# A change to a kernel

A Trainium2 kernel in raw Bass. Each change is traced through the code before it is run; then its result is given, and at the end why.

## The inputs

The reference program's inputs, by name, type and shape:

~~~text
r_bottom_output: float32 [512, 128]
ids: int32 [512, 26]
tbl_0: float32 [125000, 128]
tbl_1: float32 [1000, 128]
tbl_2: float32 [1000, 128]
tbl_3: float32 [1000, 128]
tbl_4: float32 [1250, 128]
tbl_5: float32 [1000, 128]
tbl_6: float32 [12500, 128]
tbl_7: float32 [1000, 128]
tbl_8: float32 [12500, 128]
tbl_9: float32 [1250, 128]
tbl_10: float32 [1250, 128]
tbl_11: float32 [1250, 128]
tbl_12: float32 [12500, 128]
tbl_13: float32 [12500, 128]
tbl_14: float32 [12500, 128]
tbl_15: float32 [12500, 128]
tbl_16: float32 [1000, 128]
tbl_17: float32 [1250, 128]
tbl_18: float32 [1000, 128]
tbl_19: float32 [1000, 128]
tbl_20: float32 [1000, 128]
tbl_21: float32 [12500, 128]
tbl_22: float32 [1000, 128]
tbl_23: float32 [12500, 128]
tbl_24: float32 [1250, 128]
tbl_25: float32 [1250, 128]
W_top1: float32 [479, 512]
b_top1: float32 [512]
W_top2: float32 [512, 256]
b_top2: float32 [256]
W_top3: float32 [256, 1]
~~~

## The kernel

This version passes the check below.

~~~python
import concourse.bass as bass
from concourse import mybir
from contextlib import ExitStack
P = 128
B = 512
T = B // P
D = 128
NF = 27
FP = 32
NJ = 4
Q = P // NJ
HALF = NF // 2 + 1
NBLK = 3
H1, H2 = 512, 256
C1, C2 = H1 // P, H2 // P
ONEHOT = [1, 2, 3, 5, 7, 16, 18, 19, 20, 22, 24]
GATHER = [f for f in range(26) if f not in ONEHOT]
NO = len(ONEHOT)
NG = len(GATHER)
CUT = NBLK * 4
TURN_SLOTS = [*range(1, CUT), *range(HALF, HALF + NG + 1 - CUT)]
HOT_SLOTS = [CUT, CUT + 1, NF - 2, NF - 1, *range(HALF + NG + 1 - CUT, NF - 2)]
SLOTS = [0] + [None] * (NF - 1)
for _n, _s in enumerate(TURN_SLOTS):
    SLOTS[_s] = GATHER[_n] + 1
for _n, _s in enumerate(HOT_SLOTS):
    SLOTS[_s] = ONEHOT[_n] + 1
ROWS = [*range(NF), CUT, CUT + 1, NF - 1, NF - 1, CUT + 1]
PAIR_ROWS = {0: [(CUT, 2, (0, 1)), (NF, 2, (0, 1)), (NF + 4, 1, (1,))], 1: [(NF - 2, 2, (0, 1)), (NF + 2, 2, (1, 1))]}
COPIES = {1: (0, 0), 2: (0, 1), 3: (1, 0), 4: (0, 2), 6: (1, 1)}
OP = 125
ORS = [8] * 10 + [10]
OR = max(ORS)
HALF_OF = [r // 2 for r in ORS]
BEFORE = [sum(ORS[:i]) for i in range(NO + 1)]
NPAIRS = (NO + 1) // 2
TB = 4
_cuts = [0, TB, 2 * TB, CUT - 1, NG - 1, NG]
BATCHES = list(zip(_cuts[:-1], _cuts[1:]))
NBT = len(BATCHES)
PACE = {4 + 3 * n: ("hot", n) for n in range(1, NO + 1)}
PACE.update({42: ("gram", 1), 43: ("gram", 2), 45: ("gram", 3), 47: ("gram", 4), 49: ("l1", 1), 51: ("l1", 2),
             53: ("l2", 1), 54: ("gram", 5), 56: ("l1", 3), 58: ("l1", 4)})
NBANK = 2
NTBL = 3
NPAIR = 3
WARM = 20
GH = 16
NH = Q // GH
GB = GH // 2
GW = HALF
def steps():
    hot = [("hot", i) for i in range(NO)]
    turn = [[("turn", t, n) for n in range(NBT)] for t in range(T)]
    gram = [[("gram", t, h) for h in range(NH)] for t in range(T)]
    l1 = [[("l1", t, g) for g in range(2)] for t in range(T)]
    l2 = [[("l2", t, m) for m in range(C2)] for t in range(T)]
    merge, l3 = ([(layer, t) for t in range(T)] for layer in ("merge", "l3"))
    early = turn[0] + turn[1]
    out = hot[:3]
    for n, x in enumerate(hot[3:]):
        out += early[n:n + 1] + [x]
    out += early[NO - 3:]
    out += [gram[0][0], turn[2][0], gram[0][1], merge[0], gram[1][0], turn[2][1], turn[2][2], gram[1][1], merge[1]]
    out += [l1[0][0], turn[2][3], l1[0][1], turn[2][4], ("bottom", 1), *l2[0], gram[2][0], l3[0]]
    out += [l1[1][0], turn[3][0], l1[1][1], gram[2][1], merge[2], turn[3][1], *l2[1], turn[3][2], ("bottom", 2), l3[1]]
    out += [l1[2][0], turn[3][3], l1[2][1], turn[3][4], ("bottom", 3)]
    return out + [*gram[3], merge[3], ("rest", T - 1), *l2[2], ("last", T - 1), l3[2], *l2[3], l3[3]]
STEPS = steps()
L1_ENDS = [("l1", t, 1) for t in range(T - 1)] + [("last", T - 1)]
TURNS = [x for x in STEPS if x[0] == "turn"]
TAKERS = ["act" if x[1] < 2 or x[2] != 3 else "dve" for x in TURNS]
def column(s, row):
    if row < NF:
        c = s if s < row < s + HALF else s + HALF
        return c if c != row else None
    if row < NF + 3:
        return s if ROWS[row] == NF - 1 else s + HALF
    if s == 0:
        return CUT
    return CUT + 1 if s == 1 and ROWS[row] == NF - 1 else None
def pair_place():
    places = []
    for a in range(4):
        for b in range(NBLK):
            for row in range(FP):
                c = column(4 * b + a, row)
                if c is not None:
                    i, j = sorted((SLOTS[ROWS[row]], SLOTS[c]))
                    places.append((FP * a + row, b, i * NF - i * (i + 1) // 2 + j - i - 1))
    return places
def tower(nc, bottom, ids, ids_t, tbls, hot_tbls, w1p, w1b, w2, small, out):
    fp32, fp32r, bf16, i32 = (mybir.dt.float32, mybir.dt.float32r, mybir.dt.bfloat16, mybir.dt.int32)
    ALU = mybir.AluOpType
    ACT = mybir.ActivationFunctionType
    ctx = ExitStack()
    with ctx:
        def sb(name, shape, dt=fp32):
            return ctx.enter_context(nc.sbuf_tensor(name, shape, dt))
        def ps(name, shape):
            return ctx.enter_context(nc.psum_tensor(name, shape, fp32))
        def sem(name):
            return ctx.enter_context(nc.semaphore(name))
        ident = sb("ident", [P, P])
        ids_sb = sb("ids_sb", [P, T, 26], i32)
        emb = sb("emb", [P, 2, NG, D])
        bot_sb = sb("bot_sb", [P, T, P])
        embT = sb("embT", [P, T, Q, NJ, FP])
        z_sb = sb("z_sb", [P, 2, 2, NBLK + 1, NJ, Q])
        place_i = sb("place_i", [P, NBLK + 1, NJ, Q], i32)
        far = sb("far", [P, NBLK, NJ, Q])
        row_no = sb("row_no", [P, NJ, Q])
        main_row = sb("main_row", [P, 1])
        other = sb("other", [P, NBLK, NJ, Q], i32)
        corner = sb("corner", [P, NJ, Q], i32)
        w1p_sb = sb("w1p_sb", [P, NBLK, H1])
        w1b_sb = sb("w1b_sb", [P, H1])
        w2_sb = sb("w2_sb", [P, C1, H2])
        small_sb = sb("small_sb", [P, C1 + 2 * C2])
        b1_sb = small_sb[:, 0:C1]
        b2_sb = small_sb[:, C1:C1 + C2]
        w3_sb = small_sb[:, C1 + C2:]
        h1_sb = sb("h1_sb", [P, C1, P])
        h2_sb = sb("h2_sb", [P, C2, P])
        y_sb = sb("y_sb", [P, T])
        warm_sb = sb("warm_sb", [P, B], bf16)
        row_i = sb("row_i", [P, 2, OR], i32)
        row_f = sb("row_f", [P, 2, OR])
        tbl_sb = sb("tbl_sb", [P, NTBL, OR, D])
        upper_sb = sb("upper_sb", [P, 2, OR, D], fp32r)
        lower_sb = sb("lower_sb", [P, 2, OR, D], fp32r)
        ids_bc = sb("ids_bc", [P, NTBL, 2, B], i32)
        hot = sb("hot", [P, 2, OR, B], fp32r)
        turn_ps = [ps(f"turn_ps{i}", [P, TB * P]) for i in range(NBANK)]
        gram_ps = [ps(f"gram_ps{h}", [P, 2, B]) for h in range(NH)]
        mlp_ps = ps("mlp_ps", [P, 2, B])
        pair_ps = [*gram_ps, mlp_ps]
        h1_pair = [mlp_ps[:, c // 2, c % 2 * P:(c % 2 + 1) * P] for c in range(C1)]
        h1_last = [mlp_ps[:, 0, 0:P], turn_ps[0][:, 0:P], turn_ps[1][:, 0:P], gram_ps[0][:, 0, 0:P]]
        h2_pair = [mlp_ps[:, 1, m * P:(m + 1) * P] for m in range(C2)]
        h2_last = [mlp_ps[:, m, 0:P] for m in range(C2)]
        y_ps = mlp_ps[:, 1, 3 * P:3 * P + 1]
        ids_in = sem("ids_in")
        bottom_in = sem("bottom_in")
        bottom_out = sem("bottom_out")
        w1_in, w2_in, small_in = sem("w1_in"), sem("w2_in"), sem("small_in")
        tbl_in = [sem(f"tbl_in{i}") for i in range(NTBL)]
        first_in = sem("first_in")
        idbc_in = [sem(f"idbc_in{i}") for i in range(NTBL)]
        gathered = [[sem(f"gathered{t}_{n}") for n in range(NBT)] for t in range(T)]
        const_set = sem("const_set")
        ident_zero = sem("ident_zero")
        place_set = sem("place_set")
        row_ready = sem("row_ready")
        less_ready = sem("less_ready")
        upper_ready = sem("upper_ready")
        lower_ready = sem("lower_ready")
        hot_ready = sem("hot_ready")
        warm_ready = sem("warm_ready")
        place_ready = sem("place_ready")
        other_ready = sem("other_ready")
        merged = sem("merged")
        z_rest_ready = sem("z_rest_ready")
        z0_ready = sem("z0_ready")
        turn_done = sem("turn_done")
        hot_done = sem("hot_done")
        hot_out = [sem(f"hot_out{n}") for n in range(NPAIR)]
        turn_out = {"act": sem("turn_out_act"), "dve": sem("turn_out_dve")}
        gram_done = sem("gram_done")
        gram_out = {"act": sem("gram_out_act"), "dve": sem("gram_out_dve")}
        l1_done, l2_done, l3_done = sem("l1_done"), sem("l2_done"), sem("l3_done")
        h1_ready = {"act": sem("h1_act"), "dve": sem("h1_dve")}
        h2_ready = sem("h2_ready")
        y_out = sem("y_out")
        stored = sem("stored")
        block = ctx.enter_context(nc.Block())
        def wait_copied(eng, bank, whole=True):
            n = len(range(bank, NPAIRS, NPAIR))
            eng.wait_ge(hot_out[bank], n + (whole and (NPAIRS - 1) % NPAIR == bank))
        def wait_turned(eng, u):
            e = TAKERS[u]
            eng.wait_ge(turn_out[e], sum(TAKERS[v] == e for v in range(u + 1)))
        def wait_features(eng, t):
            last = TURNS.index(("turn", t, NBT - 1))
            for e in ("act", "dve"):
                n = sum(TAKERS[v] == e for v in range(last + 1))
                if n:
                    eng.wait_ge(turn_out[e], n)
            if t == 0:
                for bank in range(NPAIR):
                    wait_copied(eng, bank, whole=False)
                eng.wait_ge(bottom_out, 1)
        def take_turn(eng, copy, x):
            u = TURNS.index(x)
            s0, s1 = BATCHES[x[2]]
            eng.wait_ge(turn_done, u + 1)
            src = turn_ps[u % NBANK][:, 0:(s1 - s0) * P].rearrange("p (s j q) -> p j q s", s=s1 - s0, j=NJ)
            first = TURN_SLOTS[s0]
            dst = embT[:, x[1], :, :, first:first + s1 - s0].rearrange("p q j s -> p j q s")
            copy(dst, src).then_inc(turn_out[TAKERS[u]], 1)
        def take_gram(eng, copy, t, h, quadrants, who):
            eng.wait_ge(gram_done, t * NH + h + 1)
            if h == 0 and t >= 2:
                eng.wait_ge(l1_done, 2 * (t - 1))
            for j in quadrants:
                for a in range(4):
                    nb = NBLK + (a < 2)
                    own = gram_ps[h][FP * j:FP * (j + 1), :, j % 2 * 2 * GW + a:]
                    own = bass.AP(own.tensor, own.offset, [own.ap[0], [GW, 2], [4, nb], [B, 2], [4 * GW, GB]])
                    dst = z_sb[FP * a:FP * (a + 1), t % 2, :, 0:nb, j, h * GH:(h + 1) * GH]
                    last = copy(dst.rearrange("p w b (k q) -> p w b k q", k=2), own)
            last.then_inc(gram_out[who], 1)
        def merge(dve, t):
            for e in ("act", "dve"):
                dve.wait_ge(gram_out[e], NH * (t + 1))
            part = z_sb[:, t % 2]
            nc.vector.copy_predicated(part[:, 0, 1:NBLK], other[:, 1:NBLK], part[:, 1, 1:NBLK])\
                .then_inc(z_rest_ready, 1)
            nc.vector.copy_predicated(part[:, 0, 0], other[:, 0], part[:, 1, 0]).then_inc(merged, 1)
            dve.wait_ge(merged, t + 1)
            nc.vector.copy_predicated(part[0:2 * FP, 0, 0], corner[0:2 * FP], part[0:2 * FP, 0, NBLK])\
                .then_inc(z0_ready, 1)
        def place_masks(dve):
            dve.wait_ge(place_set, 1)
            for a in range(4):
                quad = slice(FP * a, FP * (a + 1))
                nc.vector.tensor_scalar(far[quad], place_i[quad, 0:NBLK], float(-FP * a - a - HALF // 2), None,
                                        ALU.add).then_inc(place_ready, 1)
                nc.vector.tensor_scalar(row_no[quad], place_i[quad, 0], float(-FP * a), None, ALU.add)\
                    .then_inc(place_ready, 1)
            dve.wait_ge(place_ready, 8)
            nc.vector.tensor_tensor(far[:], far[:], far[:], ALU.mult).then_inc(place_ready, 1)
            nc.vector.tensor_scalar(main_row[:], row_no[:, 0, 0:1], NF + 1.5, None, ALU.is_lt).then_inc(place_ready, 1)
            nc.vector.tensor_scalar(corner[:], row_no[:], NF + 2.5, None, ALU.is_gt)
            dve.wait_ge(place_ready, 10)
            nc.vector.tensor_scalar(other[:], far[:], float((HALF // 2 - 1) ** 2) + 0.5, main_row[:, 0:1],
                                    ALU.is_gt, ALU.mult).then_inc(other_ready, 1)
            dve.wait_ge(other_ready, 1)
        def relu(eng, who, out, src, bias):
            if who == "act":
                return nc.scalar.activation(out, src, ACT.Relu, bias=bias)
            return nc.vector.tensor_scalar(out, src, bias, 0.0, ALU.add, ALU.max)
        def h1_place(t):
            return h1_pair if t < T - 1 else h1_last
        def h1_taker(t, c):
            return ("act", "dve")[c // 2 if t < T - 1 else c % 2]
        def layer1_out(eng, who, t):
            if t == 0:
                eng.wait_ge(small_in, 16)
            for c in range(C1):
                if h1_taker(t, c) == who:
                    eng.wait_ge(l1_done, 2 * t + (c // 2 if t < T - 1 else c) + 1)
                    relu(eng, who, h1_sb[:, c, :], h1_place(t)[c], b1_sb[:, c:c + 1]).then_inc(h1_ready[who], 1)
        def layer2_out(eng, who, t):
            place = h2_pair if t < T - 1 else h2_last
            for m in range(C2):
                if who == ("act" if t < T - 1 or m == 0 else "dve"):
                    eng.wait_ge(l2_done, t + 1 if t < T - 1 else t + m + 1)
                    relu(eng, who, h2_sb[:, m, :], place[m], b2_sb[:, m:m + 1]).then_inc(h2_ready, 1)
        @block.sync
        def _(sp):
            def load_rows(a, r0, r1, table, landed):
                sp.dma_start(tbl_sb[:, a, r0:r1, :], table[:, r0:r1, :]).then_inc(landed, 16)
            def load_table(i):
                a = i % NTBL
                if i >= NTBL:
                    sp.wait_ge(lower_ready, 2 * (i - NTBL + 1))
                sp.dma_start(ids_bc[:, a, 0, :], ids_t[i:i + 1, :].to_broadcast([P, B])).then_inc(idbc_in[a], 16)
                table = hot_tbls[:, BEFORE[i]:BEFORE[i + 1], :]
                if i == 0:
                    load_rows(a, 0, HALF_OF[0], table, first_in)
                    load_rows(a, HALF_OF[0], ORS[0], table, tbl_in[a])
                else:
                    load_rows(a, 0, ORS[i], table, tbl_in[a])
            sp.dma_start(ids_sb[:], ids.rearrange("(p t) f -> p t f", p=P)).then_inc(ids_in, 16)
            load_table(0)
            load_table(1)
            for i in range(2, 5):
                load_table(i)
            sp.dma_start(bot_sb[:], bottom.rearrange("d (t n) -> d t n", t=T)).then_inc(bottom_in, 16)
            for i in range(5, NO):
                load_table(i)
            sp.dma_start(w1p_sb[:], w1p).then_inc(w1_in, 16)
            sp.dma_start(w1b_sb[:], w1b).then_inc(w1_in, 16)
            sp.dma_start(w2_sb[:], w2.rearrange("(k p) n -> p k n", p=P)).then_inc(w2_in, 16)
            sp.dma_start(small_sb[:], small).then_inc(small_in, 16)
            sp.wait_ge(y_out, T)
            sp.dma_start(out.rearrange("(p t) o -> p (t o)", t=T), y_sb[:]).then_inc(stored, 16)
            sp.wait_ge(stored, 16)
        @block.gpsimd
        def _(pool):
            pool.memset(ident[:], 0.0).then_inc(ident_zero, 1)
            pool.iota(row_i[:, 0], pattern=[[1, OR]], base=0, channel_multiplier=ORS[0]).then_inc(const_set, 1)
            pool.iota(row_i[:, 1], pattern=[[1, OR]], base=0, channel_multiplier=OR).then_inc(const_set, 1)
            pool.iota(place_i[:], pattern=[[-4, NBLK + 1], [0, NJ], [0, Q]], base=0,
                      channel_multiplier=1).then_inc(place_set, 1)
            pool.wait_ge(ident_zero, 1)
            pool.affine_select(out=ident[:], in_=ident[:], compare_op=ALU.not_equal, fill=1.0, base=0,
                               pattern=[[-1, P]], channel_multiplier=1).then_inc(const_set, 1)
            pool.wait_ge(ids_in, 16)
            for t in range(T):
                for n, (s0, s1) in enumerate(BATCHES):
                    if t >= 2:
                        pool.wait_ge(turn_done, TURNS.index(("turn", t - 2, n)) + 1)
                    for s in range(s0, s1):
                        f = GATHER[s]
                        if t * NG + s in PACE:
                            stage, n_done = PACE[t * NG + s]
                            pool.wait_ge({"hot": hot_done, "gram": gram_done, "l1": l1_done, "l2": l2_done}[stage],
                                         n_done)
                        pool.indirect_dma_start(emb[:, t % 2, s, :], None, tbls[f],
                                                bass.IndirectOffsetOnAxis(ids_sb[:, t, f:f + 1], 0))\
                            .then_inc(gathered[t][n], 16)
        @block.scalar
        def _(act):
            def less_one(i):
                a = i % NTBL
                act.wait_ge(idbc_in[a], 16 * (i // NTBL + 1))
                if i >= NTBL:
                    act.wait_ge(hot_ready, BEFORE[i - NTBL + 1])
                nc.scalar.activation(ids_bc[0:OP, a, 1, :], ids_bc[0:OP, a, 0, :], ACT.Copy, bias=-1.0)\
                    .then_inc(less_ready, 1)
            def upper_part(i):
                b, a = i % 2, i % NTBL
                if i >= 2:
                    act.wait_ge(hot_done, i - 1)
                    act.wait_ge(lower_ready, 2 * (i - 1))
                n = HALF_OF[i]
                for r in (0, n):
                    if i == 0 and r == 0:
                        act.wait_ge(first_in, 16)
                    else:
                        act.wait_ge(tbl_in[a], 16 * (i // NTBL + 1))
                    nc.scalar.copy(upper_sb[0:OP, b, r:r + n], tbl_sb[0:OP, a, r:r + n])\
                        .then_inc(upper_ready, 1)
            def pair_out(k, part):
                act.wait_ge(hot_done, min(2 * k + 2, NO))
                pair = pair_ps[k % NPAIR]
                own = [(HOT_SLOTS[2 * k], 2, (0, 1)) if 2 * k + 1 < NO else (HOT_SLOTS[2 * k], 1, (0,))]
                rows = PAIR_ROWS.get(k, own)
                row, n, of = rows[part]
                for tiles in ([slice(0, T)] if k < NPAIRS - 1 else [slice(0, 1), slice(1, T)]):
                    nt = tiles.stop - tiles.start
                    if n == 1 or of[0] == of[1]:
                        src = pair[:, of[0]:of[0] + 1].to_broadcast([P, n, B]) if n > 1 else pair[:, of[0]:of[0] + 1]
                    else:
                        src = pair[:]
                    last = nc.scalar.copy(
                        embT[:, tiles, :, :, row:row + n].rearrange("p t q j s -> p t j q s"),
                        src[:, :, tiles.start * P:tiles.stop * P].rearrange("p s (t j q) -> p t j q s", t=nt, j=NJ))
                    if part == len(rows) - 1:
                        last.then_inc(hot_out[k % NPAIR], 1)
            less_one(0)
            upper_part(0)
            less_one(1)
            for x in STEPS:
                if x[0] == "hot" and x[1] + 1 < NO:
                    upper_part(x[1] + 1)
                if x[0] == "hot":
                    i = x[1]
                    if i + 2 < NO:
                        less_one(i + 2)
                    if i in COPIES:
                        pair_out(*COPIES[i])
                    elif i % 2 == 1 or i == NO - 1:
                        pair_out(i // 2, 0)
                    if i == 8:
                        act.wait_ge(bottom_in, 16)
                        nc.scalar.copy(embT[:, :, :, :, 0].rearrange("p t q j -> p t j q"),
                                       bot_sb[:].rearrange("p t (j q) -> p t j q", j=NJ)).then_inc(bottom_out, 1)
                elif x[0] == "turn" and TAKERS[TURNS.index(x)] == "act":
                    take_turn(act, nc.scalar.copy, x)
                elif x[0] == "gram":
                    take_gram(act, nc.scalar.copy, x[1], x[2], (2, 3), "act")
                elif x in L1_ENDS:
                    layer1_out(act, "act", x[1])
                elif x[0] == "l2" and x[2] == C2 - 1:
                    layer2_out(act, "act", x[1])
                elif x[0] == "l3":
                    t = x[1]
                    act.wait_ge(l3_done, t + 1)
                    nc.scalar.copy(y_sb[:, t:t + 1], y_ps).then_inc(y_out, 1)
        @block.vector
        def _(dve):
            nc.vector.memset(warm_sb[:], 0.0).then_inc(warm_ready, 1)
            dve.wait_ge(const_set, 2)
            nc.vector.tensor_copy(row_f[:], row_i[:]).then_inc(row_ready, 1)
            dve.wait_ge(row_ready, 1)
            for i in range(NO):
                b, a = i % 2, i % NTBL
                dve.wait_ge(idbc_in[a], 16 * (i // NTBL + 1))
                if i >= 2:
                    dve.wait_ge(hot_done, i - 1)
                rows = row_f[:, int(ORS[i] == OR)]
                single = HALF_OF[0] if i == 0 else 0
                for r in range(single):
                    nc.vector.tensor_scalar(hot[0:OP, b, r, :], ids_bc[0:OP, a, 0, :], rows[0:OP, r:r + 1],
                                            None, ALU.is_equal).then_inc(hot_ready, 1)
                dve.wait_ge(less_ready, i + 1)
                for r in range(single, ORS[i], 2):
                    nc.vector.tensor_scalar(hot[0:OP, b, r:r + 2, :], ids_bc[0:OP, a, :, :], rows[0:OP, r:r + 1],
                                            None, ALU.is_equal).then_inc(hot_ready, 2)
                dve.wait_ge(upper_ready, 2 * (i + 1))
                step = HALF_OF[i] if i < 2 else ORS[i]
                for r in range(0, ORS[i], step):
                    nc.vector.tensor_tensor(lower_sb[0:OP, b, r:r + step], tbl_sb[0:OP, a, r:r + step],
                                            upper_sb[0:OP, b, r:r + step].bitcast(fp32),
                                            ALU.subtract).then_inc(lower_ready, step // HALF_OF[i])
            place_masks(dve)
            for x in STEPS:
                if x[0] == "turn" and TAKERS[TURNS.index(x)] == "dve":
                    take_turn(dve, nc.vector.tensor_copy, x)
                elif x[0] == "gram":
                    t = x[1]
                    h = x[2]
                    take_gram(dve, nc.vector.tensor_copy, t, h, (0, 1), "dve")
                elif x[0] == "merge":
                    merge(dve, x[1])
                elif x in L1_ENDS:
                    layer1_out(dve, "dve", x[1])
                elif x[0] == "l2" and x[2] == C2 - 1:
                    layer2_out(dve, "dve", x[1])
        @block.tensor
        def _(pe):
            pe.wait_ge(warm_ready, 1)
            for _ in range(WARM):
                nc.tensor.matmul(turn_ps[0][:], warm_sb[:, 0:P], warm_sb[:], start=True, stop=True)
            def hot_table(i):
                b, bank = i % 2, pair_ps[i // 2 % NPAIR][:, i % 2]
                if i // 2 >= NPAIR:
                    pe.wait_ge(hot_out[i // 2 % NPAIR], i // 2 // NPAIR)
                n = HALF_OF[i]
                for r in range(ORS[i]):
                    if r % n == 0:
                        pe.wait_ge(upper_ready, 2 * i + r // n + 1)
                    pe.wait_ge(hot_ready, BEFORE[i] + r + 1)
                    nc.tensor.matmul(bank, upper_sb[0:OP, b, r, :], hot[0:OP, b, r, :],
                                     start=(r == 0), stop=False)
                for r in range(ORS[i]):
                    if r % n == 0:
                        pe.wait_ge(lower_ready, 2 * i + r // n + 1)
                    last = nc.tensor.matmul(bank, lower_sb[0:OP, b, r, :], hot[0:OP, b, r, :],
                                            start=False, stop=(r == ORS[i] - 1))
                last.then_inc(hot_done, 1)
            def transposes(t, n):
                s0, s1 = BATCHES[n]
                u = TURNS.index(("turn", t, n))
                if n == 0 and t == 0:
                    pe.wait_ge(const_set, 3)
                pe.wait_ge(gathered[t][n], 16 * (s1 - s0))
                if u >= NBANK:
                    wait_turned(pe, u - NBANK)
                for s in range(s0, s1):
                    last = nc.tensor.transpose(turn_ps[u % NBANK][:, (s - s0) * P:(s - s0 + 1) * P],
                                               emb[:, t % 2, s, :], ident[:])
                last.then_inc(turn_done, 1)
            def gram(t, h):
                if h == 0:
                    wait_features(pe, t)
                if t == 0 and h == 1:
                    wait_copied(pe, 1)
                if t == 1 and h == 0:
                    wait_copied(pe, (NPAIRS - 1) % NPAIR)
                if t > 0:
                    for who in ("act", "dve"):
                        pe.wait_ge(gram_out[who], (t - 1) * NH + h + 1)
                n = 1 if h == 0 or 0 < t < T - 1 else 2
                for q in range(GH):
                    for j in range(0, NJ, n):
                        own = embT[:, t, h * GH + q, j:j + n, :]
                        windows = bass.AP(own.tensor, own.offset, [own.ap[0], [FP, n], [HALF, 2], [1, GW]])
                        place = (q % GB * 2 + j % 2) * 2 * GW
                        out = gram_ps[h][FP * j:FP * (j + n), q // GB, place:place + n * 2 * GW]
                        last = nc.tensor.matmul(out, own.rearrange("p j s -> p (j s)"), windows,
                                                start=True, stop=True)
                last.then_inc(gram_done, 1)
            def bottom(t, c):
                nc.tensor.matmul(h1_place(t)[c], w1b_sb[:, c * P:(c + 1) * P], bot_sb[:, t],
                                 start=True, stop=False)
            def first_bottom(t):
                if t == 0:
                    pe.wait_ge(w1_in, 32)
                    wait_copied(pe, 2)
                else:
                    pe.wait_ge(h1_ready["act"], 2 * t)
                bottom(t, 0)
            def layer1(t, g):
                if t == 0 and g == 0:
                    first_bottom(t)
                if t > 0 and g == 1:
                    pe.wait_ge(y_out, t)
                for c in (2 * g, 2 * g + 1):
                    if c > 0:
                        bottom(t, c)
                    else:
                        pe.wait_ge(z_rest_ready, t + 1)
                        pe.wait_ge(z0_ready, t + 1)
                    for b in (*range(1, NBLK), 0):
                        last = nc.tensor.matmul(h1_place(t)[c], w1p_sb[:, b, c * P:(c + 1) * P],
                                                z_sb[:, t % 2, 0, b, :, :].rearrange("p j q -> p (j q)"),
                                                start=False, stop=(b == 0))
                last.then_inc(l1_done, 1)
            def other_bottoms(t):
                for u in range(len(TURNS) - NBANK, len(TURNS)):
                    wait_turned(pe, u)
                for c in range(1, C1):
                    if c == C1 - 1:
                        for who in ("act", "dve"):
                            pe.wait_ge(gram_out[who], t * NH + 1)
                    bottom(t, c)
            def layer1_last(t):
                pe.wait_ge(z_rest_ready, T)
                for blocks in ((1, 2), (0,)):
                    if blocks == (0,):
                        pe.wait_ge(z0_ready, T)
                    for c in range(C1):
                        for b in blocks:
                            last = nc.tensor.matmul(h1_place(t)[c], w1p_sb[:, b, c * P:(c + 1) * P],
                                                    z_sb[:, t % 2, 0, b, :, :].rearrange("p j q -> p (j q)"),
                                                    start=False, stop=(b == 0))
                        if blocks == (0,):
                            last.then_inc(l1_done, 1)
            def layer2(t, m):
                if t == 0 and m == 0:
                    pe.wait_ge(w2_in, 16)
                place = h2_pair if t < T - 1 else h2_last
                if t < T - 1 and m == 0:
                    pe.wait_ge(h1_ready["dve"], 2 * t + 2)
                if t == T - 1 and m == 1:
                    pe.wait_ge(y_out, t)
                for c in range(C1):
                    if m == 0:
                        n = c % 2 if t < T - 1 else c // 2
                        pe.wait_ge(h1_ready[h1_taker(t, c)], 2 * t + n + 1)
                    last = nc.tensor.matmul(place[m], w2_sb[:, c, m * P:(m + 1) * P], h1_sb[:, c, :],
                                            start=(c == 0), stop=(c == C1 - 1))
                if t == T - 1 or m == C2 - 1:
                    last.then_inc(l2_done, 1)
            def layer3(t):
                pe.wait_ge(h2_ready, C2 * (t + 1))
                for m in range(C2):
                    last = nc.tensor.matmul(y_ps, h2_sb[:, m, :], w3_sb[:, m:m + 1],
                                            start=(m == 0), stop=(m == C2 - 1))
                last.then_inc(l3_done, 1)
            for x in STEPS:
                if x[0] == "hot":
                    hot_table(x[1])
                elif x[0] == "turn":
                    transposes(x[1], x[2])
                elif x[0] == "gram":
                    gram(x[1], x[2])
                elif x[0] == "l1":
                    layer1(x[1], x[2])
                elif x[0] == "bottom":
                    first_bottom(x[1])
                elif x[0] == "rest":
                    other_bottoms(x[1])
                elif x[0] == "last":
                    layer1_last(x[1])
                elif x[0] == "l2":
                    layer2(x[1], x[2])
                elif x[0] == "l3":
                    layer3(x[1])
def kernel(**inputs):
    import numpy as _np
    import concourse.bacc as _bacc
    from concourse import mybir as _mybir
    from concourse.bass_utils import run_bass_kernel_spmd as _run
    nc = _bacc.Bacc("TRN2", target_bir_lowering=False, num_devices=1)
    pairs = NF * (NF - 1) // 2
    w1 = _np.asarray(inputs["W_top1"])
    ids = _np.asarray(inputs["ids"])
    w1_pairs = _np.zeros((P, NBLK, H1), w1.dtype)
    for part, block, row in pair_place():
        w1_pairs[part, block] = w1[row]
    hot_tables = _np.zeros((P, BEFORE[NO], D), _np.asarray(inputs["tbl_1"]).dtype)
    for i, f in enumerate(ONEHOT):
        hot_tables[:OP, BEFORE[i]:BEFORE[i + 1]] = _np.asarray(inputs[f"tbl_{f}"]).reshape(OP, ORS[i], D)
    laid = {
        "bottom_t": _np.asarray(inputs["r_bottom_output"]).reshape(P, T, D).transpose(2, 1, 0).reshape(D, B),
        "ids": ids,
        "ids_t": ids[:, ONEHOT].T.reshape(NO, P, T).transpose(0, 2, 1).reshape(NO, B),
        **{f"tbl_{f}": inputs[f"tbl_{f}"] for f in GATHER},
        "hot_tables": hot_tables,
        "w1_pairs": w1_pairs,
        "w1_bottom": w1[pairs:],
        "W_top2": inputs["W_top2"],
        "small": _np.concatenate([_np.asarray(inputs[n]).reshape(-1, P).T for n in ("b_top1", "b_top2", "W_top3")], 1),
    }
    arrays, aps = {}, {}
    for name, a in laid.items():
        a = _np.ascontiguousarray(a)
        arrays[f"in_{name}_dram"] = a
        aps[name] = nc.dram_tensor(f"in_{name}_dram", a.shape, _mybir.dt.from_np(a.dtype),
                                   kind="ExternalInput").ap()
    out = nc.dram_tensor("out_0_dram", (B, 1), _mybir.dt.float32, kind="ExternalOutput").ap()
    tower(nc, aps["bottom_t"], aps["ids"], aps["ids_t"], {f: aps[f"tbl_{f}"] for f in GATHER}, aps["hot_tables"],
          aps["w1_pairs"], aps["w1_bottom"], aps["W_top2"], aps["small"], out)
    r = _run(nc, [arrays], core_ids=[0])
    return r.results[0]["out_0_dram"]
~~~

## The check

Each version is built for the chip and then run in the instruction-level simulator with its race detector on. The run must end, and the outputs must be finite and agree with the reference within bounds. A version can fail by a data race, a semaphore race, a deadlock, NaN or inf, wrong values, a read of memory that it has not written, or a refusal by the build. The simulator fills memory that was never written with NaN and refuses most reads of bytes that still belong to an earlier tile.

## Change 1, to the kernel above

~~~diff
--- before.py
+++ after.py
@@ -140,6 +140,7 @@
         h2_pair = [mlp_ps[:, 1, m * P:(m + 1) * P] for m in range(C2)]
         h2_last = [mlp_ps[:, m, 0:P] for m in range(C2)]
         y_ps = mlp_ps[:, 1, 3 * P:3 * P + 1]
+        y_last = turn_ps[0][:, P:P + 1]
         ids_in = sem("ids_in")
         bottom_in = sem("bottom_in")
         bottom_out = sem("bottom_out")
@@ -170,7 +171,7 @@
         gram_out = {"act": sem("gram_out_act"), "dve": sem("gram_out_dve")}
         l1_done, l2_done, l3_done = sem("l1_done"), sem("l2_done"), sem("l3_done")
         h1_ready = {"act": sem("h1_act"), "dve": sem("h1_dve")}
-        h2_ready = sem("h2_ready")
+        h2_ready = {"act": sem("h2_act"), "dve": sem("h2_dve")}
         y_out = sem("y_out")
         stored = sem("stored")
         block = ctx.enter_context(nc.Block())
@@ -242,6 +243,8 @@
             return nc.vector.tensor_scalar(out, src, bias, 0.0, ALU.add, ALU.max)
         def h1_place(t):
             return h1_pair if t < T - 1 else h1_last
+        def y_place(t):
+            return y_ps if t < T - 1 else y_last
         def h1_taker(t, c):
             return ("act", "dve")[c // 2 if t < T - 1 else c % 2]
         def layer1_out(eng, who, t):
@@ -256,7 +259,7 @@
             for m in range(C2):
                 if who == ("act" if t < T - 1 or m == 0 else "dve"):
                     eng.wait_ge(l2_done, t + 1 if t < T - 1 else t + m + 1)
-                    relu(eng, who, h2_sb[:, m, :], place[m], b2_sb[:, m:m + 1]).then_inc(h2_ready, 1)
+                    relu(eng, who, h2_sb[:, m, :], place[m], b2_sb[:, m:m + 1]).then_inc(h2_ready[who], 1)
         @block.sync
         def _(sp):
             def load_rows(a, r0, r1, table, landed):
@@ -379,7 +382,7 @@
                 elif x[0] == "l3":
                     t = x[1]
                     act.wait_ge(l3_done, t + 1)
-                    nc.scalar.copy(y_sb[:, t:t + 1], y_ps).then_inc(y_out, 1)
+                    nc.scalar.copy(y_sb[:, t:t + 1], y_place(t)).then_inc(y_out, 1)
         @block.vector
         def _(dve):
             nc.vector.memset(warm_sb[:], 0.0).then_inc(warm_ready, 1)
@@ -464,7 +467,7 @@
                 if t > 0:
                     for who in ("act", "dve"):
                         pe.wait_ge(gram_out[who], (t - 1) * NH + h + 1)
-                n = 1 if h == 0 or 0 < t < T - 1 else 2
+                n = 1 if (t, h) == (T - 1, 0) else 2
                 for q in range(GH):
                     for j in range(0, NJ, n):
                         own = embT[:, t, h * GH + q, j:j + n, :]
@@ -537,9 +540,12 @@
                 if t == T - 1 or m == C2 - 1:
                     last.then_inc(l2_done, 1)
             def layer3(t):
-                pe.wait_ge(h2_ready, C2 * (t + 1))
+                if t < T - 1:
+                    pe.wait_ge(h2_ready["act"], C2 * (t + 1))
                 for m in range(C2):
-                    last = nc.tensor.matmul(y_ps, h2_sb[:, m, :], w3_sb[:, m:m + 1],
+                    if t == T - 1:
+                        pe.wait_ge(h2_ready[("act", "dve")[m]], (C2 * t + 1, 1)[m])
+                    last = nc.tensor.matmul(y_place(t), h2_sb[:, m, :], w3_sb[:, m:m + 1],
                                             start=(m == 0), stop=(m == C2 - 1))
                 last.then_inc(l3_done, 1)
             for x in STEPS:
~~~

### Trace

1. The diff, in order.
   - `y_last = turn_ps[0][:, P:P + 1]`: a new one-column PSUM view, in the bank that also holds `h1_last[1]`.
   - `h2_ready` becomes two semaphores, "act" and "dve".
   - `y_place(t)` gives `y_ps` for t<3 and `y_last` for t=3.
   - `layer2_out` increments `h2_ready[who]`.
   - The act engine's y copy reads `y_place(t)`.
   - `gram`: n is 1 only at (t,h)=(3,0), else 2. Before, n was 2 only at (0,1) and (3,1).
   - `layer3`: waits are split by t, and by m at t=3. The output is `y_place(t)`.

2. `y_last` shape and legality. `turn_ps[0]` is [128, 512] fp32, one 2 KiB bank. Column 128 starts at byte 512, which is inside the bank and 4-byte aligned. The matmul has stationary `h2_sb[:, m, :]` [128,128] and moving `w3_sb[:, m:m+1]` [128,1], so the output is [128,1] and matches. ScalarE may read PSUM. Legal.

3. Does the y group at t=3 disturb a live value in `turn_ps[0]`? The Trainium skill's PSUM page says a matmul with `first_mm` clears the written-bits of the whole bank for the quadrants it writes, and leaves data alone. The other tenant is `h1_last[1]`, `turn_ps[0][:, 0:P]`. Its accumulation stops in `layer1_last` (`stop=(b == 0)`), earlier on the PE queue than l2[3] and l3[3]. Its reader is dve, since `h1_taker(3,1)` is ("act","dve")[1]. `layer2(3, 0)` at c=1 has n=0 and waits `h1_ready["dve"]` >= 7. The dve total from t<3 is 2 per tile, 6, so 7 is exactly the c=1 relu of t=3. PE passes this before `layer3(3)`, so that reader has finished.

4. Other users of that bank: warm-up matmuls and transposes, drained by takers. `other_bottoms(3)` runs `wait_turned` for the last two turns before `bottom(3,1)` reuses the bank, and l3[3] comes later on the queue. After l3[3] nothing on PE remains. The act copy of `y_last` waits `l3_done` >= 4, reached by the last matmul's increment. No two engines are in this bank at once.

5. Counts of the split `h2_ready`. For t=0,1,2 the condition `who == ("act" if t < T - 1 or m == 0 else "dve")` makes act do both m, giving act 2, 4, 6. At t=3 act does m=0, value 7, and dve does m=1, value 1. `layer3(t<3)` waits act >= 2(t+1), i.e. 2, 4, 6, so both relus are included. At t=3, m=0 waits act >= `(C2 * t + 1, 1)[0]` = 7, and m=1 waits dve >= 1. All values are attainable, and each semaphore now has one incrementing engine. No other `h2_ready` user is left with the old name: the only mentions are the definition, `layer2_out` and `layer3`.

6. Can a wait cycle arise? At t=3 the PE issues l2 m=0, increments `l2_done` to 4, then m=1 after `y_out` >= 3, then `l2_done` 5. Act's m=0 relu waits 3+0+1=4 and dve's m=1 waits 5. Both come before `layer3(3)` on PE. `y_out` 3 needs the act copy of t=2, which follows l3[2]; STEPS ends `("last", 3), *l2... l3[2], *l2[3], l3[3]`, and act's loop handles l3[2] before its l2[3] branch. No cycle.

7. The earlier start of the m=0 y matmul is the delicate overlap: it may run while dve still reads `h2_last[1]`, `mlp_ps[:, 1, 0:P]`. If the target were still `y_ps`, in mlp bank 1, that would be a bank conflict. `y_last` lies in `turn_ps[0]`, a different bank, so the overlap is between separate banks. The only SBUF read then is `h2_sb[:, 0]`, while dve writes `h2_sb[:, 1]`: disjoint.

8. Is `h2_sb` overwritten at t=3 while `layer3(2)` reads it? Act first waits `l3_done` >= 3 for its y copy, before its m=0 relu. Dve waits `l2_done` 5, whose matmul followed PE's wait on `y_out` 3, itself after `l3_done` 3. Closed. `l2[3]` m=1 writing mlp bank 1 also follows that `y_out` wait, so the copy of `y_ps` for t=2 is out.

9. `gram` geometry at n=2. GW=HALF=14. j takes 0 and 2. Stationary is `(j s)`, 64 columns; windows are 2×2×14=56 columns; the output is partitions 0–63 or 64–127, columns `place` to `place+56`. For q=0, place=0; q=5, 10·28=280; q=7, 14·28=392, ending at 448 <= 512. q=8 goes to bank 1 with place 0. Each output fits one bank.

10. Are the values read the same? For j=1, partitions 32–63 are rows of j=1; columns place+28..place+55 are windows of j=1. `take_gram` reads partitions `FP*j` from column `j % 2 * 2 * GW + a`, which is 28+a for j=1. At n=1, place for j=1 was (2q+1)·28, the same columns. The cross blocks (rows j=1, columns of j=0) are extra and read by nobody: maximum offset per query is 28+1+14+12=55 within the 56 step. Each matmul is `start=True, stop=True`, so bit clearing loses nothing.

11. Is anything read sooner at n=2? The union over j of stationary and windows is embT[:, t, all j, all 32 slots] either way, and h==0 still runs `wait_features(pe, t)` first. At t=0 that covers the turns, hot copies (last pair's first tile with `whole=False`) and `bottom_out`; at t=1 `wait_copied(pe, 2)` covers the last pair's other tiles. Both precede the loop.

12. Do the extra cross blocks overwrite data still being taken? They hit the same banks of `gram_ps[h]`. For t>0 PE waits both `gram_out[who]` >= (t-1)·2+h+1: (1,0) needs 1, (2,1) needs 4. Each take increments once after its final copy, so both engines are done with that h. At t=0 banks `gram_ps[0]` and `[1]` were pair banks, and `wait_copied` for every bank precedes (0,0). Takers wait `gram_done` from the last matmul, and the skill states MATMULs complete in program order.

13. (3,0) keeps n=1 and its old columns. `h1_last[3]`, in `gram_ps[0]`, is still gated by `gram_out` >= 7 in `other_bottoms`. Unaffected. The fewer matmuls change timing only; every dependency above rests on a semaphore.

14. Weighing: no fault was found. The riskiest new access is the t=3 m=0 y matmul issued while dve reads mlp bank 1; `y_last = turn_ps[0][:, P:P + 1]` together with the `h1_ready["dve"]` >= 7 wait in `layer2(3, 0)` closes it. The forecast is a pass.

Verdict before the run: it passes the check (chance of passing: 95 in 100).

### Result

The version passed the check. It also gave the right result on a Trainium2 chip.

## Why change 1 passed

A near version failed with a data race:

~~~text
PsumBankConflict: PSUM bank conflict (core 0): PE WRITE(mlp_ps) and the earlier Activation READ(mlp_ps) both use PSUM bank 7, partitions 0-31, and nothing orders them: the earlier instruction is Activation instruction #94 and engine PE is only synchronized with Activation instructions through #93.
Prior Instruction I-501 : ACT Activation wait:S[l2_done]>=1 out=[dt.float32@h2_sb_set+128:[[256, 128], [1, 128]]] in=[dt.float32@mlp_ps_set+640:[[1024, 128], [1, 128]], dt.float32@small_sb_set+5:[[8, 128], [1, 1]], 1, 0] func=ActivationFunctionType.Relu  update:S[h2_act]++1
[cut]
~~~

From that version to this one:

~~~diff
--- before.py
+++ after.py
@@ -141,4 +141,5 @@
         h2_last = [mlp_ps[:, m, 0:P] for m in range(C2)]
         y_ps = mlp_ps[:, 1, 3 * P:3 * P + 1]
+        y_last = turn_ps[0][:, P:P + 1]
         ids_in = sem("ids_in")
         bottom_in = sem("bottom_in")
@@ -243,4 +244,6 @@
         def h1_place(t):
             return h1_pair if t < T - 1 else h1_last
+        def y_place(t):
+            return y_ps if t < T - 1 else y_last
         def h1_taker(t, c):
             return ("act", "dve")[c // 2 if t < T - 1 else c % 2]
@@ -380,5 +383,5 @@
                     t = x[1]
                     act.wait_ge(l3_done, t + 1)
-                    nc.scalar.copy(y_sb[:, t:t + 1], y_ps).then_inc(y_out, 1)
+                    nc.scalar.copy(y_sb[:, t:t + 1], y_place(t)).then_inc(y_out, 1)
         @block.vector
         def _(dve):
@@ -538,10 +541,10 @@
                     last.then_inc(l2_done, 1)
             def layer3(t):
+                if t < T - 1:
+                    pe.wait_ge(h2_ready["act"], C2 * (t + 1))
                 for m in range(C2):
-                    if (t, m) == (T - 1, C2 - 1):
-                        pe.wait_ge(h2_ready["dve"], 1)
-                    else:
-                        pe.wait_ge(h2_ready["act"], C2 * t + m + 1)
-                    last = nc.tensor.matmul(y_ps, h2_sb[:, m, :], w3_sb[:, m:m + 1],
+                    if t == T - 1:
+                        pe.wait_ge(h2_ready[("act", "dve")[m]], (C2 * t + 1, 1)[m])
+                    last = nc.tensor.matmul(y_place(t), h2_sb[:, m, :], w3_sb[:, m:m + 1],
                                             start=(m == 0), stop=(m == C2 - 1))
                 last.then_inc(l3_done, 1)
~~~

The most exposed place is the layer-3 output sharing a bank with a layer-2 output still being read. The PSUM page's rule, which the message applies, is that two engines must not use one bank and quadrant at once, even in different columns. `y_ps` and `h2_pair` both lie in `mlp_ps[:, 1, ...]`.

In the near version, each m had its own wait, outside t=3, m=1 `pe.wait_ge(h2_ready["act"], C2 * t + m + 1)`. At t=0, m=0 that is 1, so PE could write `y_ps` while Activation still read `h2_pair[1]`. The message names that read: `mlp_ps_set+640`, which is 512+128, after `wait:S[l2_done]>=1`. PE was "only synchronized with Activation instructions through #93", one short of #94.

Here `if t < T - 1: pe.wait_ge(h2_ready["act"], C2 * (t + 1))` puts both relus before the first write.

At t=3 the per-m wait remains, and DVE may still read `h2_last[1]` in `mlp_ps[:, 1, 0:P]`. There `y_last = turn_ps[0][:, P:P + 1]`, reached through `y_place`, moves the write to another bank, and `h1_ready["dve"]` at 7 has already retired that bank's last reader. The near version's t=3 overlap on `y_ps` is likely a second conflict; not run.

The trace in hindsight. Step 7 decided it, with steps 3 to 5: the early write lands in `turn_ps[0]`, whose reader is done, and tiles 0 to 2 wait for 2, 4 and 6. Step 5 gives those counts without saying that they also keep the `mlp_ps` bank free, which is what the near run shows.

Step 6 is false in its quote: "`("last", 3), *l2... l3[2]`". The code has `*l2[2], ("last", T - 1), l3[2], *l2[3], l3[3]`; the conclusion stands.

Step 7 is false in "The only SBUF read then is `h2_sb[:, 0]`". The matmul also reads `w3_sb[:, m:m + 1]`, which nobody is writing then.

Step 4's "drained by takers" holds for the transposes only: no taker reads the warm-up matmuls, which PE queue order puts before them. Step 13 is too wide in "every dependency above rests on a semaphore": steps 3, 4 and 12 also rest on PE program order, and step 8 on that of the act engine. The conclusions stand.

The recounted 7, 55, 448 and 4 hold. The pass agrees with the trace on the n=2 Gram windows.

To carry over. When a wait for several readers is split so that a matmul may start after the first, check whether its PSUM output shares a bank with operands the later readers still use. Either keep the full wait or confirm that the new bank's last reader is already awaited.
